# A change to a kernel

A Trainium2 kernel in raw Bass. Each change is traced through the code before it is run; then its result is given, and at the end why.

## The inputs

From the reference program:

~~~python
kernel_name = 'mk_vit_tower_d1_tok_img1024_r4_b8f14a'
~~~

The reference program's inputs, by name, type and shape:

~~~text
x: float32 [64, 3, 64, 64]
L0_tok_W: float32 [256, 768]
L0_tok_b: float32 [256]
L0_tok_pos_emb: float32 [16, 256]
L0_attn_W_DQ: float32 [128, 16]
L0_attn_W_UQ: float32 [16, 128]
L0_attn_W_DKV: float32 [256, 16]
L0_attn_W_UKV: float32 [32, 256]
L0_attn_W_QR: float32 [64, 16]
L0_attn_W_KR: float32 [64, 16]
L0_attn_W_O: float32 [16, 16]
L0_attn_q_norm_w: float32 [16]
L0_attn_k_norm_w: float32 [16]
L0_ffn_W1: float32 [4, 256, 1024]
L0_ffn_b1: float32 [4, 1024]
L0_ffn_W2: float32 [4, 1024, 256]
L0_ffn_b2: float32 [4, 256]
L0_ffn_Wu: float32 [256, 1]
L0_ffn_bu: float32 [1]
~~~

## The kernel

This version passes the check below. Parts that the changes do not touch are left out, as marked.

~~~python
from contextlib import ExitStack
import numpy as np
import concourse.bass as bass
from concourse import mybir
F32 = mybir.dt.float32
F32R = mybir.dt.float32r
ALU = mybir.AluOpType
ACT = mybir.ActivationFunctionType
AXX = mybir.AxisListType.X
P = 128
D = 256
NC_ = D // P
H, HD = 16, 16
HC = P // HD
T = 16
IMGS = 64
TOK = IMGS * T
GROUPS = TOK // P
GI = P // T
HALF_GROUPS = GROUPS // 2
HT = TOK // 2
KF = 768 // P
E = 4
FF = 1024
FC = FF // P
CLS = 4
LN_EPS = 1e-5
RMS_EPS = 1.1920929e-07
SCALE = HD ** -0.5
MASKED = -1e30
LN3 = float(np.log(3.0))
THRESH = [None, -LN3, 0.0, LN3]
XR = 3
UNITS = [(0, 0), (1, 0), (0, 1), (1, 1), (2, 0), (2, 1), (3, 0), (3, 1)]
STAGES = 8
STEPS = STAGES * HALF_GROUPS
SETUP = {}
# ... lines 38 to 42 left out
SETUP_W = _at
KEEP = {}
_at = 0
for _n, _w in (("pos", 256), ("wq", 256), ("wu", 256), ("b1", 32), ("bu", 1), ("ident", 128),
               ("block", HC), ("causal", T)):
    KEEP[_n] = (_at, _at + _w)
    _at += _w
KEEP_W = _at
def build(nc, x, wtok, setup, keep, w1, w2, b2, out, h2s, ws):
    with ExitStack() as ctx:
        def sb(name, shape, dt=F32):
            return ctx.enter_context(nc.sbuf_tensor(name, shape, dt))
        def sem(name):
            return ctx.enter_context(nc.semaphore(name))
        keep_sb = sb("keep_sb", [P, KEEP_W])
# ... lines 58 to 60 left out
        wbd = sb("wbd", [P, 4, P])
        u_sb = sb("u_sb", [P, 2, P])
        wqk = sb("wqk", [P, D])
# ... lines 64 to 75 left out
        hres = sb("hres", [P, 4, D])
        normed = sb("normed", [P, 4, D])
        kbuf = sb("kbuf", [P, 4, D])
        tbuf = sb("tbuf", [P, 4, 2, P])
        qkt = sb("qkt", [P, 4, 4, P])
        vx = sb("vx", [P, 4, H, HD + 1])
        bd = sb("bd", [P, 2, 2, HC, P])
        sq = bd[:, :, 0, :, :].rearrange("p r h t -> p r (h t)")[:, :, 0:2 * D].rearrange("p r (c f) -> p r c f", c=2)
        bnst = sb("bnst", [P, 4, 6])
        mv = sb("mv", [P, 2 * GROUPS, 2])
        ve = sb("ve", [P, 2 * GROUPS])
        rstd = sb("rstd", [P, 2 * GROUPS])
        neghalf = sb("neghalf", [P, 2 * H])
        ssq = sb("ssq", [P, 4, 2 * H])
        rinv = sb("rinv", [P, 4, 2 * H])
        mx = sb("mx", [P, 4, 2 * GI])
        rsum = sb("rsum", [P, 4, H])
        zr = sb("zr", [P, GROUPS])
# ... lines 94 to 96 left out
        wmix = sb("wmix", [P, GROUPS, 4])
        def kp(name):
            a, b = KEEP[name]
            return keep_sb[:, a:b]
        def st(name, rows=P):
            a, b = SETUP[name]
            return raw[0:rows, a:b]
        bank = [ctx.enter_context(nc.psum_tensor(f"bank{i}", [P, 512], F32)) for i in range(8)]
        projb = bank
        ld_keep, ld_setup, ld_wtok, ld_b2 = sem("ld_keep"), sem("ld_setup"), sem("ld_wtok"), sem("ld_b2")
# ... lines 107 to 112 left out
        setup_pe, setup_u, setup_done, ones_ready = sem("setup_pe"), sem("setup_u"), sem("setup_done"), sem("ones_ready")
        patch_done, hnt_done, proj_done, qkt_done = sem("patch_done"), sem("hnt_done"), sem("proj_done"), sem("qkt_done")
        score_done, pt_done, ctx_done, x2t_done = sem("score_done"), sem("pt_done"), sem("ctx_done"), sem("x2t_done")
        stats_ready, hn_ready, hnt_ready = sem("stats_ready"), sem("hn_ready"), sem("hnt_ready")
        sq_ready, v_ready, ssq_ready, rinv_ready = sem("sq_ready"), sem("v_ready"), sem("ssq_ready"), sem("rinv_ready")
        qk_ready, qkt_ready = sem("qk_ready"), sem("qkt_ready")
        qbd0_ready, qbd1_ready = sem("qbd0_ready"), sem("qbd1_ready")
        s_ready, p_ready, pt_ready = sem("s_ready"), sem("p_ready"), sem("pt_ready")
        pbd0_ready, pbd1_ready = sem("pbd0_ready"), sem("pbd1_ready")
        stats2_ready, x2_ready = sem("stats2_ready"), sem("x2_ready")
# ... lines 123 to 128 left out
        def wslots(m):
            s = (m // 2) % 2
            hi, lo = ((w2h, w2l) if m % 2 else (w1h, w1l))
            return (hi[s][:, :, :].rearrange("p a b -> p (a b)"), lo[s][:, :, :].rearrange("p a b -> p (a b)"))
        EARLY = {8 + i: (i // 4, i % 4) for i in range(16)}
# ... lines 134 to 145 left out
        def qbd(g, c):
            o = bd[:, g % 2, c, :, :].rearrange("p b (h q) -> p b h q", h=HC)
            a = qkt[:, g % 4, c, :].rearrange("p (b q) -> p b q", b=GI).unsqueeze(2).to_broadcast([P, GI, HC, T])
            m = kp("block").unsqueeze(1).unsqueeze(3).to_broadcast([P, GI, HC, T])
            return o, a, m
        def pbd(g, c):
            o = bd[:, g % 2, c, :, :].rearrange("p h (b q) -> p h b q", b=GI)
            a = tbuf[:, g % 4, c, :].rearrange("p (h q) -> p h q", h=HC).unsqueeze(2).to_broadcast([P, HC, GI, T])
            m = kp("block").unsqueeze(1).unsqueeze(3).to_broadcast([P, HC, GI, T])
            return o, a, m
        def wait_bd_free(eng, s, g):
            gg = g % 4
            if s == 3:
                if gg >= 2:
                    eng.wait_ge(score_done, g - 1)
                elif g >= 4:
                    eng.wait_ge(ctx_done, g - 1)
            elif gg < 2:
                eng.wait_ge(score_done, g + 3)
            else:
                eng.wait_ge(ctx_done, g - 1)
        block = ctx.enter_context(nc.Block())
        @block.sync
        def _(sp):
            def load_x(g):
                if g >= XR:
                    sp.wait_ge(patch_done, g - XR + 1)
                sp.dma_start(xt[:, g % XR, :, :], x[g]).then_inc(ld_x[g % XR], 16)
            def load_raw(m):
                if m == 0:
                    sp.wait_ge(setup_done, 1)
                else:
                    sp.wait_ge(wl_ready, 4 * m)
                e = m // 2
                if m % 2 == 0:
                    sp.dma_start(raw[:, :].rearrange("p (c f) -> p c f", c=NC_),
                                 w1[e].rearrange("(c p) f -> p c f", p=P)).then_inc(ld_raw, 16)
                else:
                    sp.dma_start(raw[:, :].rearrange("p (c f) -> p c f", c=FC),
                                 w2[e].rearrange("(c p) f -> p c f", p=P)).then_inc(ld_raw, 16)
            def load_acc(hf):
                for gg in range(4):
                    sp.wait_ge(st_h2[gg], 16 * (hf + 1))
                sp.wait_ge(st_w, 16 * (hf + 1))
                rows = h2s[hf * HT:(hf + 1) * HT, :].rearrange("(b j i) d -> j b i d", j=CLS, i=4)
                wrows = ws[hf * HT:(hf + 1) * HT, :].rearrange("(b j i) d -> j b i d", j=CLS, i=4)
                for j in range(CLS):
                    sp.dma_start(acc[:, hf * CLS + j, :], rows[j]).then_inc(ld_acc[hf], 16)
                    sp.dma_start(wcls[:, hf * CLS + j, :], wrows[j]).then_inc(ld_acc[hf], 16)
            sp.dma_start(keep_sb[:, :], keep).then_inc(ld_keep, 16)
            sp.dma_start(raw[:, 0:SETUP_W], setup).then_inc(ld_setup, 16)
            load_x(0)
# ... lines 198 to 207 left out
            load_x(6)
            load_raw(3)
# ... lines 210 to 222 left out
        def _(pe):
            ident = kp("ident")
            def mm(o, a, b, first, last, group=True):
                return pe.matmul(o, a, b, start=first, stop=last, skip_group_check=not group)
            def setup_products():
                pe.wait_ge(ld_keep, 16)
                pe.wait_ge(ld_setup, 16)
                for c in range(2):
                    r = mm(bank[5][:, c * P:(c + 1) * P], st("wuv", HD)[:, c * P:(c + 1) * P], st("wo", HD), True, True)
# ... lines 232 to 235 left out
                mm(bank[4][:, 2 * P:3 * P], st("wkr", 64), st("wqr", 64), True, True)
                pe.wait_ge(setup_u, 1)
                for c in range(2):
                    r = mm(bank[4][:, 3 * P:4 * P], st("wdkv")[:, c * P:(c + 1) * P], u_sb[:, c, :], c == 0, c == 1)
                r.then_inc(setup_pe, 1)
            def step(s, g):
                gg, base = g % 4, g - g % 4
                if s == 0:
                    pe.wait_ge(ld_x[g % XR], 16 * (g // XR + 1))
                    if g == 0:
                        pe.wait_ge(ld_wtok, 16)
                    if g >= 4:
                        pe.wait_ge(x2tl_ready, g - 3)
                    for c in range(KF):
                        r = mm(bank[gg][:, 0:D], xt[:, g % XR, c, :], wtok_sb[:, c, :], c == 0, c == KF - 1)
                    r.then_inc(patch_done, 1)
                elif s == 1:
                    pe.wait_ge(hn_ready, g + 1)
                    for c in range(NC_):
                        r = pe.transpose(bank[gg][:, c * P:(c + 1) * P], normed[:, gg, c * P:(c + 1) * P], ident)
                    r.then_inc(hnt_done, 1)
                elif s == 2:
                    if g == 0:
                        pe.wait_ge(setup_done, 1)
                    pe.wait_ge(hnt_ready, base + 2 * (gg % 2) + 2 if gg < 2 else g + 1)
                    if gg >= 2:
                        pe.wait_ge(qk_ready, g - 1)
                    for c in range(NC_):
                        r = mm(bank[2 * (g % 2) + c][:, :], tbuf[:, gg, c, :],
                               wbd[:, :, :].rearrange("p a b -> p (a b)"), True, True)
                    r.then_inc(proj_done, 1)
                elif s == 3:
                    pe.wait_ge(qk_ready, base + 3 + gg // 2)
                    for c in range(NC_):
                        pe.transpose(bank[gg][:, c * P:(c + 1) * P], normed[:, gg, c * P:(c + 1) * P], ident)
                    for c in range(NC_):
                        r = pe.transpose(bank[gg][:, (2 + c) * P:(3 + c) * P], kbuf[:, gg, c * P:(c + 1) * P], ident)
                    r.then_inc(qkt_done, 1)
                elif s == 4:
                    pe.wait_ge(qbd0_ready, g + 1)
                    pe.wait_ge(qbd1_ready, g + 1)
                    for c in range(NC_):
                        for b in range(GI):
                            o = (c * GI + b) * T
                            r = mm(bank[gg][:, o:o + T], bd[:, g % 2, c, b, :],
                                   qkt[:, gg, 2 + c, b * T:(b + 1) * T], True, True)
                    r.then_inc(score_done, 1)
                elif s == 5:
                    pe.wait_ge(p_ready, g + 1)
                    for c in range(NC_):
                        r = pe.transpose(bank[gg][:, c * P:(c + 1) * P], kbuf[:, gg, c * P:(c + 1) * P], ident)
                    r.then_inc(pt_done, 1)
                elif s == 6:
                    pe.wait_ge(pbd0_ready, g + 1)
                    pe.wait_ge(pbd1_ready, g + 1)
                    for h in range(H):
                        r = mm(bank[gg][:, h * (HD + 1):(h + 1) * (HD + 1)], bd[:, g % 2, h // HC, h % HC, :],
                               vx[:, gg, h, :], True, True)
                    r.then_inc(ctx_done, 1)
                else:
                    pe.wait_ge(x2_ready, g + 1)
                    for c in range(NC_):
                        r = pe.transpose(bank[gg][:, c * P:(c + 1) * P], normed[:, gg, c * P:(c + 1) * P], ident)
                    r.then_inc(x2t_done, 1)
            def layer1(n, fc):
                e, hf = UNITS[n]
                k = n * FC + fc
                if fc == 0:
                    pe.wait_ge(wl_ready, 4 * (2 * e + 1))
                    pe.wait_ge(x2tl_ready, 4 * (hf + 1))
                if k >= 2:
                    pe.wait_ge(hid_ready, k - 1)
                f = slice(fc * P, (fc + 1) * P)
                ps = bank[4 + k % 2]
# ... lines 310 to 314 left out
            def layer2(n, fc):
                e, hf = UNITS[n]
                if fc == 0:
                    pe.wait_ge(wl_ready, 4 * (2 * e + 2))
                    if n:
                        pe.wait_ge(acc_ready, 2 * n)
                pe.wait_ge(hidl_ready, n * FC + fc + 1)
                for j in range(CLS):
                    t = slice(j * P, (j + 1) * P)
# ... lines 324 to 341 left out
        def _(act):
            def step(s, g):
                gg = g % 4
                if s == 1:
                    act.wait_ge(hnt_done, g + 1)
                    act.activation(tbuf[:, gg, :, :], bank[gg][:, 0:D].rearrange("p (a b) -> p a b", a=2),
                                   ACT.Copy).then_inc(hnt_ready, 1)
                elif s == 2:
                    act.wait_ge(proj_done, g + 1)
                    if g >= 2:
                        act.wait_ge(ssq_ready, g - 1)
                    for c in range(NC_):
                        r = act.activation(sq[:, g % 2, c, :], bank[2 * (g % 2) + c][:, 0:2 * P], ACT.Square)
                    r.then_inc(sq_ready, 1)
                    if g == 0:
                        act.wait_ge(ones_ready, 1)
                    for c in range(NC_):
                        r = act.activation(vx[:, gg, c * HC:(c + 1) * HC, 0:HD],
                                           bank[2 * (g % 2) + c][:, 3 * P:4 * P].rearrange("p (h d) -> p h d", h=HC),
                                           ACT.Copy)
                    r.then_inc(v_ready, 1)
                elif s == 3:
                    act.wait_ge(qkt_done, g + 1)
                    act.activation(qkt[:, gg, :, :], bank[gg][:, :].rearrange("p (a b) -> p a b", a=4),
                                   ACT.Copy).then_inc(qkt_ready, 1)
                elif s == 4:
                    act.wait_ge(s_ready, g + 1)
                    act.activation(kbuf[:, gg, :], kbuf[:, gg, :], ACT.Exp).then_inc(p_ready, 1)
                elif s == 5:
                    act.wait_ge(pt_done, g + 1)
                    act.activation(tbuf[:, gg, :, :], bank[gg][:, 0:D].rearrange("p (a b) -> p a b", a=2),
                                   ACT.Copy).then_inc(pt_ready, 1)
                elif s == 6:
                    act.wait_ge(stats2_ready, g + 1)
                    act.dma_start(h2s[g * P:(g + 1) * P, :], hres[:, gg, :]).then_inc(st_h2[gg], 16)
                elif s == 7:
                    act.wait_ge(x2t_done, g + 1)
                    for c in range(NC_):
                        r = act.activation(
                            x2t_h[:, c, g // 4, :].rearrange("p (j g b i) -> p g b j i", j=CLS, g=4, i=4)[:, gg],
                            bank[gg][:, c * P:(c + 1) * P].rearrange("p (b j i) -> p b j i", j=CLS, i=4), ACT.Copy)
                    r.then_inc(x2th_ready, 1)
            def routing(hf):
                gs = slice(4 * hf, 4 * hf + 4)
                act.wait_ge(z_ready, hf + 1)
                act.activation(ez[:, gs], zt[:, gs], ACT.Exp, scale=-1.0).then_inc(ez_ready, 1)
                act.wait_ge(wmix_ready, hf + 1)
                act.dma_start(ws[hf * HT:(hf + 1) * HT, :].rearrange("(g p) i -> p g i", p=P),
                              wmix[:, gs, :]).then_inc(st_w, 16)
            def split_hi(m, quarter):
                act.wait_ge(ld_raw, 16 * (m + 1))
                wait_slot_free(act, m)
                f = slice(quarter * 512, (quarter + 1) * 512)
                act.activation(wslots(m)[0][:, f], raw[:, f], ACT.Copy).then_inc(wh_ready, 1)
            def hidden(n, fc):
                e, _ = UNITS[n]
                k = n * FC + fc
                act.wait_ge(l1_done, k + 1)
                if k >= 2:
                    act.wait_ge(hidl_ready, k - 1)
                b1 = kp("b1")[:, e * FC + fc:e * FC + fc + 1]
                act.activation(hid_h[:, fc, :], bank[4 + k % 2][:, :], ACT.Relu, bias=b1)
                act.activation(hid[:, k % 2, :], bank[4 + k % 2][:, :], ACT.Relu, bias=b1).then_inc(hid_ready, 1)
            for q in range(STEPS):
                step(q // 4, q % 4)
# ... lines 407 to 420 left out
        def _(pool):
            chained = [0]
            def link(ins):
                chained[0] += 1
                ins.then_inc(pool_chain, 1)
                pool.wait_ge(pool_chain, chained[0])
            def rsqrt(o, a, w):
                return pool.tensor_tensor(o, a, neghalf[:, 0:w], ALU.pow)
            def normalise(g, at, ready):
                gg = g % 4
                link(rsqrt(rstd[:, at:at + 1], ve[:, at:at + 1], 1))
                pool.tensor_scalar(normed[:, gg, :], hres[:, gg, :], mv[:, at, 0:1], rstd[:, at:at + 1],
                                   ALU.subtract, ALU.mult).then_inc(ready, 1)
            def spread(g, src, ready):
                pool.tensor_tensor(*src(g, 1), ALU.mult).then_inc(ready, 1)
            def step(s, g):
                gg = g % 4
                if s == 0:
                    pool.wait_ge(stats_ready, g + 1)
                    normalise(g, g, hn_ready)
                elif s == 2:
                    pool.wait_ge(ssq_ready, g + 1)
                    rsqrt(rinv[:, gg, :], ssq[:, gg, :], 2 * H).then_inc(rinv_ready, 1)
                elif s == 3:
                    pool.wait_ge(qkt_ready, g + 1)
                    wait_bd_free(pool, s, g)
                    spread(g, qbd, qbd1_ready)
                elif s == 5:
                    pool.wait_ge(pt_ready, g + 1)
                    wait_bd_free(pool, s, g)
                    spread(g, pbd, pbd1_ready)
                elif s == 6:
                    pool.wait_ge(stats2_ready, g + 1)
                    normalise(g, GROUPS + g, x2_ready)
            def split_lo(m, quarter):
                pool.wait_ge(wh_ready, 4 * m + quarter + 1)
                hi, lo = wslots(m)
                f = slice(quarter * 512, (quarter + 1) * 512)
                pool.tensor_tensor(lo[:, f], raw[:, f], hi[:, f].bitcast(F32), ALU.subtract).then_inc(wl_ready, 1)
            pool.memset(neghalf[:, :], -0.5).then_inc(ones_ready, 1)
            link(pool.memset(vx[:, :, :, :].rearrange("p a b c -> p (a b c)"), 1.0))
# ... lines 462 to 472 left out
        def _(dve):
            chained = [0]
            def link(ins):
                chained[0] += 1
                ins.then_inc(dve_chain, 1)
                dve.wait_ge(dve_chain, chained[0])
            def setup_weights():
                dve.wait_ge(setup_pe, 1)
                dve.tensor_copy(u_sb[:, :, :].rearrange("p a b -> p (a b)"), bank[5][:, 0:2 * P]).then_inc(setup_u, 1)
                dve.wait_ge(ld_keep, 16)
                link(dve.tensor_tensor(kp("pos"), kp("pos"), st("bias"), ALU.add))
                link(dve.tensor_tensor(wqk[:, :], kp("wq"), st("wk"), ALU.mult))
# ... lines 485 to 488 left out
                dve.tensor_tensor(wbd[:, 2, :], wbd[:, 2, :], kp("wq")[:, 0:P], ALU.mult).then_inc(setup_done, 1)
            def stats(gg, at):
                link(dve.bn_stats(bnst[:, gg, :], hres[:, gg, :]))
                link(dve.bn_aggr(mv[:, at, :], bnst[:, gg, :]))
                return dve.tensor_scalar(ve[:, at:at + 1], mv[:, at, 1:2], LN_EPS, None, ALU.add)
            def heads(ap):
                return ap.rearrange("p (h d) -> p h d", d=HD)
            def norm_qk(g):
                gg = g % 4
                dve.wait_ge(rinv_ready, g + 1)
                dve.wait_ge(v_ready, g + 1)
                for c in range(NC_):
                    ps = bank[2 * (g % 2) + c]
                    f = slice(c * P, (c + 1) * P)
                    r0 = 2 * HC * c
                    rb = rinv[:, gg, r0:r0 + 2 * HC].unsqueeze(2).to_broadcast([P, 2 * HC, HD])
                    dve.tensor_tensor(heads(normed[:, gg, f]), heads(ps[:, 0:P]), rb[:, 0:HC], ALU.mult)
                    r = dve.tensor_tensor(heads(kbuf[:, gg, f]), heads(ps[:, P:2 * P]), rb[:, HC:2 * HC], ALU.mult)
                link(r)
                link(dve.tensor_tensor(kbuf[:, gg, :], kbuf[:, gg, :], wqk[:, :], ALU.mult))
                for c in range(NC_):
                    f = slice(c * P, (c + 1) * P)
                    r = dve.tensor_tensor(kbuf[:, gg, f], kbuf[:, gg, f], bank[2 * (g % 2) + c][:, 2 * P:3 * P], ALU.add)
                r.then_inc(qk_ready, 1)
            def step(s, g):
                gg = g % 4
                if s == 0:
                    dve.wait_ge(patch_done, g + 1)
                    if g >= 4:
                        dve.wait_ge(st_h2[gg], 16)
                    link(dve.tensor_tensor(hres[:, gg, :], bank[gg][:, 0:D], kp("pos"), ALU.add))
                    stats(gg, g).then_inc(stats_ready, 1)
                elif s == 2:
                    dve.wait_ge(sq_ready, g + 1)
                    link(dve.tensor_reduce(ssq[:, gg, :], sq[:, g % 2, :, :].rearrange("p c (h d) -> p (c h) d", d=HD),
                                           AXX, ALU.add))
                    dve.tensor_scalar(ssq[:, gg, :], ssq[:, gg, :], 1.0 / HD, RMS_EPS, ALU.mult,
                                      ALU.add).then_inc(ssq_ready, 1)
                    if gg:
                        norm_qk(g - 1)
                    if gg == 3:
                        norm_qk(g)
                elif s == 3:
                    dve.wait_ge(qkt_ready, g + 1)
                    wait_bd_free(dve, s, g)
                    dve.tensor_tensor(*qbd(g, 0), ALU.mult).then_inc(qbd0_ready, 1)
                elif s == 4:
                    dve.wait_ge(score_done, g + 1)
                    sc = kbuf[:, gg, :].rearrange("p (a k) -> p a k", k=T)
                    link(dve.scalar_tensor_tensor(sc, bank[gg][:, 0:D].rearrange("p (a k) -> p a k", k=T), SCALE,
                                                  kp("causal").unsqueeze(1).to_broadcast([P, 2 * GI, T]),
                                                  ALU.mult, ALU.add))
                    link(dve.tensor_reduce(mx[:, gg, :], sc, AXX, ALU.max))
                    dve.tensor_tensor(sc, sc, mx[:, gg, :].unsqueeze(2).to_broadcast([P, 2 * GI, T]),
                                      ALU.subtract).then_inc(s_ready, 1)
                elif s == 5:
                    dve.wait_ge(pt_ready, g + 1)
                    wait_bd_free(dve, s, g)
                    dve.tensor_tensor(*pbd(g, 0), ALU.mult).then_inc(pbd0_ready, 1)
                elif s == 6:
                    dve.wait_ge(ctx_done, g + 1)
                    cx = bank[gg][:, 0:H * (HD + 1)].rearrange("p (h d) -> p h d", d=HD + 1)
                    link(dve.reciprocal(rsum[:, gg, :], cx[:, :, HD]))
                    link(dve.tensor_tensor(heads(kbuf[:, gg, :]), cx[:, :, 0:HD],
                                           rsum[:, gg, :].unsqueeze(2).to_broadcast([P, H, HD]), ALU.mult))
                    link(dve.tensor_tensor(hres[:, gg, :], hres[:, gg, :], kbuf[:, gg, :], ALU.add))
                    at = GROUPS + g
                    stats(gg, at).then_inc(stats2_ready, 1)
                    link(dve.scalar_tensor_tensor(kbuf[:, gg, :], hres[:, gg, :], mv[:, at, 0:1], kp("wu"),
                                                  ALU.subtract, ALU.mult, accum_out=zr[:, g:g + 1]))
                elif s == 7:
                    dve.wait_ge(x2th_ready, g + 1)
                    for c in range(NC_):
                        def cols(t):
                            return t[:, c, g // 4, :].rearrange("p (j g b i) -> p g b j i", j=CLS, g=4, i=4)[:, gg]
                        r = dve.tensor_tensor(cols(x2t_l), bank[gg][:, c * P:(c + 1) * P].rearrange(
                            "p (b j i) -> p b j i", j=CLS, i=4), cols(x2t_h).bitcast(F32), ALU.subtract)
                    r.then_inc(x2tl_ready, 1)
            def routing(hf):
                gs = slice(4 * hf, 4 * hf + 4)
                dve.wait_ge(x2_ready, 4 * (hf + 1))
                link(dve.tensor_tensor(zt[:, gs], zr[:, gs], rstd[:, GROUPS + 4 * hf:GROUPS + 4 * hf + 4], ALU.mult))
                dve.tensor_scalar(zt[:, gs], zt[:, gs], kp("bu"), None, ALU.add).then_inc(z_ready, 1)
                dve.wait_ge(ez_ready, hf + 1)
                link(dve.tensor_scalar(uu[:, gs], ez[:, gs], 1.0, None, ALU.add))
# ... lines 574 to 580 left out
            def hidden_lo(n, fc):
                k = n * FC + fc
                dve.wait_ge(hid_ready, k + 1)
                dve.tensor_tensor(hid_l[:, fc, :], hid[:, k % 2, :], hid_h[:, fc, :].bitcast(F32),
                                  ALU.subtract).then_inc(hidl_ready, 1)
            def mix(n):
                e, hf = UNITS[n]
                def w(j):
                    i = (e - j) % 4
                    return wcls[:, hf * CLS + j, i:i + 1]
# ... lines 591 to 623 left out
def kernel(**inputs):
# ... lines 625 to 631 left out
    at = {k[len("L0_attn_"):]: v for k, v in a.items() if k.startswith("L0_attn_")}
    def chunks(w):
        return w.reshape(2, P, -1).transpose(1, 0, 2).reshape(P, -1)
    def rows(v):
        return np.broadcast_to(v.reshape(1, -1), (P, v.size))
    f32 = np.float32
    setup = np.zeros((P, SETUP_W), f32)
    keep = np.zeros((P, KEEP_W), f32)
    def put(t, where, name, v):
        s = where[name][0]
        t[:v.shape[0], s:s + v.shape[1]] = v
    put(setup, SETUP, "wdq", np.tile(at["W_DQ"], (1, HC)))
    put(setup, SETUP, "wuq", np.tile(at["W_UQ"].T, (1, HC)))
    put(setup, SETUP, "wdkv", chunks(np.tile(at["W_DKV"], (1, HC))))
    put(setup, SETUP, "wuk", chunks(np.tile(at["W_UKV"][:HD].T, (1, HC))))
    put(setup, SETUP, "wkr", np.tile(at["W_KR"], (1, HC)))
    put(setup, SETUP, "wqr", np.tile(at["W_QR"], (1, HC)))
    put(setup, SETUP, "wuv", at["W_UKV"][HD:])
    put(setup, SETUP, "wo", np.tile(at["W_O"].T, (1, HC)))
    put(setup, SETUP, "wk", rows(np.tile(at["k_norm_w"], H)))
    put(setup, SETUP, "bias", rows(a["L0_tok_b"]))
    pos = a["L0_tok_pos_emb"].reshape(4, 4, D).transpose(1, 0, 2).reshape(T, D)
    put(keep, KEEP, "pos", np.tile(pos, (GI, 1)))
    put(keep, KEEP, "wq", rows(np.tile(at["q_norm_w"], H)))
# ... lines 656 to 668 left out
    aps = [nc.dram_tensor(n, v.shape, mybir.dt.from_np(v.dtype), kind="ExternalInput").ap() for n, v in arrays.items()]
    out = nc.dram_tensor("out", (IMGS, T, D), F32, kind="ExternalOutput").ap()
    h2s = nc.dram_tensor("h2_rows", (TOK, D), F32, kind="Internal").ap()
    ws = nc.dram_tensor("mix_rows", (TOK, 4), F32, kind="Internal").ap()
# ... lines 673 to 676 left out
~~~

## The check

Each version is built for the chip and then run in the instruction-level simulator with its race detector on. The run must end, and the outputs must be finite and agree with the reference within bounds. A version can fail by a data race, a semaphore race, a deadlock, NaN or inf, wrong values, a read of memory that it has not written, or a refusal by the build. The simulator fills memory that was never written with NaN and refuses most reads of bytes that still belong to an earlier tile. The race detector takes semaphore waits and drains, with what follows from them, as order. Queue order serves between TensorE's matmuls and transposes, except in the row-tile case below; on another engine it does not order a compute instruction's write after an earlier compute instruction's read, whatever the distance. It also counts as data races, when nothing orders them, two engines on one PSUM bank and 32-partition quadrant, reads included; two matmuls from different row tiles of one tiling mode into one bank and quadrant; and two Pool instructions in which different Q7 cores both read or both write the same 16 partitions, the cores being counted from each operand's start partition. A wait on an engine's compute instruction covers its earlier compute instructions. Most reads of SBUF or PSUM bytes last written under another tensor's name are refused, padding included.

## Change 1, to the kernel above

~~~diff
--- before.py
+++ after.py
@@ -4,6 +4,8 @@
 from concourse import mybir
 F32 = mybir.dt.float32
 F32R = mybir.dt.float32r
+BF16 = mybir.dt.bfloat16
+FP16 = mybir.dt.float16
 ALU = mybir.AluOpType
 ACT = mybir.ActivationFunctionType
 AXX = mybir.AxisListType.X
@@ -29,8 +31,9 @@
 SCALE = HD ** -0.5
 MASKED = -1e30
 LN3 = float(np.log(3.0))
+PARTS = [(0, 0), (0, 1), (0, 2), (1, 0), (1, 1)]
 THRESH = [None, -LN3, 0.0, LN3]
-XR = 3
+XR = 2
 UNITS = [(0, 0), (1, 0), (0, 1), (1, 1), (2, 0), (2, 1), (3, 0), (3, 1)]
 STAGES = 8
 STEPS = STAGES * HALF_GROUPS
@@ -44,7 +47,7 @@
 KEEP = {}
 _at = 0
 for _n, _w in (("pos", 256), ("wq", 256), ("wu", 256), ("b1", 32), ("bu", 1), ("ident", 128),
-               ("block", HC), ("causal", T)):
+               ("block", HC), ("causal", T), ("eps", 2)):
     KEEP[_n] = (_at, _at + _w)
     _at += _w
 KEEP_W = _at
@@ -59,8 +62,6 @@
         xt = sb("xt", [P, XR, KF, P])
         wtok_sb = sb("wtok_sb", [P, KF, D])
         wbd = sb("wbd", [P, 4, P])
-        u_sb = sb("u_sb", [P, 2, P])
-        wqk = sb("wqk", [P, D])
         b2_sb = sb("b2_sb", [P, E, D])
         w1h = [sb(f"w1h{i}", [P, NC_, FF], F32R) for i in range(2)]
         w1l = [sb(f"w1l{i}", [P, NC_, FF], F32R) for i in range(2)]
@@ -77,15 +78,17 @@
         normed = sb("normed", [P, 4, D])
         kbuf = sb("kbuf", [P, 4, D])
         tbuf = sb("tbuf", [P, 4, 2, P])
-        qkt = sb("qkt", [P, 4, 4, P])
-        vx = sb("vx", [P, 4, H, HD + 1])
-        bd = sb("bd", [P, 2, 2, HC, P])
-        sq = bd[:, :, 0, :, :].rearrange("p r h t -> p r (h t)")[:, :, 0:2 * D].rearrange("p r (c f) -> p r c f", c=2)
+        u_sb = tbuf[:, 3, :, :]
+        wqk = keep_sb[:, KEEP["wq"][0]:KEEP["wq"][1]]
+        sp16 = sb("sp16", [P, 4, 2, 2, P], FP16)
+        kt3 = sb("kt3", [P, 4, 3, 2, P], BF16)
+        v3 = sb("v3", [P, 4, 3, H, HD + 1], BF16)
+        bd = sb("bd", [P, 2, 4, HC, P], FP16)
+        sq = bd[:, :, :, :, :].rearrange("p r a h t -> p r (a h t)").bitcast(F32)[:, :, 0:2 * D].rearrange(
+            "p r (c f) -> p r c f", c=2)
         bnst = sb("bnst", [P, 4, 6])
         mv = sb("mv", [P, 2 * GROUPS, 2])
-        ve = sb("ve", [P, 2 * GROUPS])
         rstd = sb("rstd", [P, 2 * GROUPS])
-        neghalf = sb("neghalf", [P, 2 * H])
         ssq = sb("ssq", [P, 4, 2 * H])
         rinv = sb("rinv", [P, 4, 2 * H])
         mx = sb("mx", [P, 4, 2 * GI])
@@ -101,8 +104,10 @@
         def st(name, rows=P):
             a, b = SETUP[name]
             return raw[0:rows, a:b]
-        bank = [ctx.enter_context(nc.psum_tensor(f"bank{i}", [P, 512], F32)) for i in range(8)]
-        projb = bank
+        psum = ctx.enter_context(nc.psum_tensor("psum", [P, 8, 512], F32))
+        bank = [psum[:, i, :] for i in range(8)]
+        def proj_banks(g):
+            return psum[:, 2 * (g % 2):2 * (g % 2) + 2, :]
         ld_keep, ld_setup, ld_wtok, ld_b2 = sem("ld_keep"), sem("ld_setup"), sem("ld_wtok"), sem("ld_b2")
         ld_x = [sem(f"ld_x{i}") for i in range(XR)]
         ld_raw = sem("ld_raw")
@@ -113,13 +118,13 @@
         setup_pe, setup_u, setup_done, ones_ready = sem("setup_pe"), sem("setup_u"), sem("setup_done"), sem("ones_ready")
         patch_done, hnt_done, proj_done, qkt_done = sem("patch_done"), sem("hnt_done"), sem("proj_done"), sem("qkt_done")
         score_done, pt_done, ctx_done, x2t_done = sem("score_done"), sem("pt_done"), sem("ctx_done"), sem("x2t_done")
-        stats_ready, hn_ready, hnt_ready = sem("stats_ready"), sem("hn_ready"), sem("hnt_ready")
-        sq_ready, v_ready, ssq_ready, rinv_ready = sem("sq_ready"), sem("v_ready"), sem("ssq_ready"), sem("rinv_ready")
-        qk_ready, qkt_ready = sem("qk_ready"), sem("qkt_ready")
-        qbd0_ready, qbd1_ready = sem("qbd0_ready"), sem("qbd1_ready")
-        s_ready, p_ready, pt_ready = sem("s_ready"), sem("p_ready"), sem("pt_ready")
-        pbd0_ready, pbd1_ready = sem("pbd0_ready"), sem("pbd1_ready")
-        stats2_ready, x2_ready = sem("stats2_ready"), sem("x2_ready")
+        stats_ready, std_ready, hn_ready, hnt_ready = sem("stats_ready"), sem("std_ready"), sem("hn_ready"), sem("hnt_ready")
+        sq_ready, va_ready, vrest_ready, v_ready = sem("sq_ready"), sem("va_ready"), sem("vrest_ready"), sem("v_ready")
+        ssq_ready, rms_ready, qk_ready = sem("ssq_ready"), sem("rms_ready"), sem("qk_ready")
+        qka_ready, krest_ready, k_ready = sem("qka_ready"), sem("krest_ready"), sem("k_ready")
+        qbd_ready, pbd_ready = sem("qbd_ready"), sem("pbd_ready")
+        s_ready, p_ready, pta_ready = sem("s_ready"), sem("p_ready"), sem("pta_ready")
+        stats2_ready, std2_ready, x2_ready = sem("stats2_ready"), sem("std2_ready"), sem("x2_ready")
         x2th_ready, x2tl_ready = sem("x2th_ready"), sem("x2tl_ready")
         z_ready, ez_ready, wmix_ready = sem("z_ready"), sem("ez_ready"), sem("wmix_ready")
         wh_ready, wl_ready = sem("wh_ready"), sem("wl_ready")
@@ -143,16 +148,6 @@
                     eng.wait_ge(l1_done, FC * (n + 1))
                 else:
                     eng.wait_ge(l2_done, 2 * (n + 1))
-        def qbd(g, c):
-            o = bd[:, g % 2, c, :, :].rearrange("p b (h q) -> p b h q", h=HC)
-            a = qkt[:, g % 4, c, :].rearrange("p (b q) -> p b q", b=GI).unsqueeze(2).to_broadcast([P, GI, HC, T])
-            m = kp("block").unsqueeze(1).unsqueeze(3).to_broadcast([P, GI, HC, T])
-            return o, a, m
-        def pbd(g, c):
-            o = bd[:, g % 2, c, :, :].rearrange("p h (b q) -> p h b q", b=GI)
-            a = tbuf[:, g % 4, c, :].rearrange("p (h q) -> p h q", h=HC).unsqueeze(2).to_broadcast([P, HC, GI, T])
-            m = kp("block").unsqueeze(1).unsqueeze(3).to_broadcast([P, HC, GI, T])
-            return o, a, m
         def wait_bd_free(eng, s, g):
             gg = g % 4
             if s == 3:
@@ -205,8 +200,8 @@
             load_x(4)
             load_raw(2)
             load_x(5)
+            load_raw(3)
             load_x(6)
-            load_raw(3)
             load_acc(0)
             load_x(7)
             load_acc(1)
@@ -260,25 +255,28 @@
                     pe.wait_ge(hnt_ready, base + 2 * (gg % 2) + 2 if gg < 2 else g + 1)
                     if gg >= 2:
                         pe.wait_ge(qk_ready, g - 1)
+                        pe.wait_ge(vrest_ready, g - 1)
                     for c in range(NC_):
                         r = mm(bank[2 * (g % 2) + c][:, :], tbuf[:, gg, c, :],
                                wbd[:, :, :].rearrange("p a b -> p (a b)"), True, True)
                     r.then_inc(proj_done, 1)
                 elif s == 3:
                     pe.wait_ge(qk_ready, base + 3 + gg // 2)
+                    pe.wait_ge(vrest_ready, base + 3 + gg // 2)
                     for c in range(NC_):
                         pe.transpose(bank[gg][:, c * P:(c + 1) * P], normed[:, gg, c * P:(c + 1) * P], ident)
                     for c in range(NC_):
                         r = pe.transpose(bank[gg][:, (2 + c) * P:(3 + c) * P], kbuf[:, gg, c * P:(c + 1) * P], ident)
                     r.then_inc(qkt_done, 1)
                 elif s == 4:
-                    pe.wait_ge(qbd0_ready, g + 1)
-                    pe.wait_ge(qbd1_ready, g + 1)
+                    pe.wait_ge(qbd_ready, g + 1)
+                    pe.wait_ge(k_ready, g + 1)
                     for c in range(NC_):
                         for b in range(GI):
                             o = (c * GI + b) * T
-                            r = mm(bank[gg][:, o:o + T], bd[:, g % 2, c, b, :],
-                                   qkt[:, gg, 2 + c, b * T:(b + 1) * T], True, True)
+                            for n, (a, m) in enumerate(PARTS):
+                                r = mm(bank[gg][:, o:o + T], bd[:, g % 2, 2 * a + c, b, :],
+                                       kt3[:, gg, m, c, b * T:(b + 1) * T], n == 0, n == len(PARTS) - 1)
                     r.then_inc(score_done, 1)
                 elif s == 5:
                     pe.wait_ge(p_ready, g + 1)
@@ -286,11 +284,13 @@
                         r = pe.transpose(bank[gg][:, c * P:(c + 1) * P], kbuf[:, gg, c * P:(c + 1) * P], ident)
                     r.then_inc(pt_done, 1)
                 elif s == 6:
-                    pe.wait_ge(pbd0_ready, g + 1)
-                    pe.wait_ge(pbd1_ready, g + 1)
+                    pe.wait_ge(pbd_ready, g + 1)
+                    pe.wait_ge(v_ready, g + 1)
                     for h in range(H):
-                        r = mm(bank[gg][:, h * (HD + 1):(h + 1) * (HD + 1)], bd[:, g % 2, h // HC, h % HC, :],
-                               vx[:, gg, h, :], True, True)
+                        c, hc = h // HC, h % HC
+                        for n, (a, m) in enumerate(PARTS):
+                            r = mm(bank[gg][:, h * (HD + 1):(h + 1) * (HD + 1)], bd[:, g % 2, 2 * a + c, hc, :],
+                                   v3[:, gg, m, h, :], n == 0, n == len(PARTS) - 1)
                     r.then_inc(ctx_done, 1)
                 else:
                     pe.wait_ge(x2_ready, g + 1)
@@ -340,39 +340,46 @@
                     layer2(n, fc)
         @block.scalar
         def _(act):
+            def two(ap):
+                return ap.rearrange("p (a b) -> p a b", a=2)
+            def std(at, ready, wait):
+                act.wait_ge(*wait)
+                act.activation(rstd[:, at:at + 1], mv[:, at, 1:2], ACT.Sqrt, bias=kp("eps")[:, 0:1]).then_inc(ready, 1)
             def step(s, g):
                 gg = g % 4
-                if s == 1:
+                if s == 0:
+                    if g == 0:
+                        act.wait_ge(ld_keep, 16)
+                    std(g, std_ready, (stats_ready, g + 1))
+                elif s == 1:
                     act.wait_ge(hnt_done, g + 1)
-                    act.activation(tbuf[:, gg, :, :], bank[gg][:, 0:D].rearrange("p (a b) -> p a b", a=2),
-                                   ACT.Copy).then_inc(hnt_ready, 1)
+                    act.activation(tbuf[:, gg, :, :], two(bank[gg][:, 0:D]), ACT.Copy).then_inc(hnt_ready, 1)
                 elif s == 2:
                     act.wait_ge(proj_done, g + 1)
                     if g >= 2:
                         act.wait_ge(ssq_ready, g - 1)
-                    for c in range(NC_):
-                        r = act.activation(sq[:, g % 2, c, :], bank[2 * (g % 2) + c][:, 0:2 * P], ACT.Square)
-                    r.then_inc(sq_ready, 1)
+                    ps = proj_banks(g)
+                    act.activation(sq[:, g % 2, :, :], ps[:, :, 0:2 * P], ACT.Square).then_inc(sq_ready, 1)
                     if g == 0:
                         act.wait_ge(ones_ready, 1)
-                    for c in range(NC_):
-                        r = act.activation(vx[:, gg, c * HC:(c + 1) * HC, 0:HD],
-                                           bank[2 * (g % 2) + c][:, 3 * P:4 * P].rearrange("p (h d) -> p h d", h=HC),
-                                           ACT.Copy)
-                    r.then_inc(v_ready, 1)
+                    act.activation(v3[:, gg, 0, :, 0:HD].rearrange("p (c h) d -> p c h d", c=NC_),
+                                   ps[:, :, 3 * P:4 * P].rearrange("p c (h d) -> p c h d", h=HC),
+                                   ACT.Copy).then_inc(va_ready, 1)
+                    act.wait_ge(ssq_ready, g + 1)
+                    act.activation(rinv[:, gg, :], ssq[:, gg, :], ACT.Sqrt, scale=1.0 / HD,
+                                   bias=kp("eps")[:, 1:2]).then_inc(rms_ready, 1)
                 elif s == 3:
                     act.wait_ge(qkt_done, g + 1)
-                    act.activation(qkt[:, gg, :, :], bank[gg][:, :].rearrange("p (a b) -> p a b", a=4),
-                                   ACT.Copy).then_inc(qkt_ready, 1)
+                    act.activation(sp16[:, gg, 0, :, :], two(bank[gg][:, 0:D]), ACT.Copy)
+                    act.activation(kt3[:, gg, 0, :, :], two(bank[gg][:, D:2 * D]), ACT.Copy).then_inc(qka_ready, 1)
                 elif s == 4:
                     act.wait_ge(s_ready, g + 1)
                     act.activation(kbuf[:, gg, :], kbuf[:, gg, :], ACT.Exp).then_inc(p_ready, 1)
                 elif s == 5:
                     act.wait_ge(pt_done, g + 1)
-                    act.activation(tbuf[:, gg, :, :], bank[gg][:, 0:D].rearrange("p (a b) -> p a b", a=2),
-                                   ACT.Copy).then_inc(pt_ready, 1)
+                    act.activation(sp16[:, gg, 0, :, :], two(bank[gg][:, 0:D]), ACT.Copy).then_inc(pta_ready, 1)
                 elif s == 6:
-                    act.wait_ge(stats2_ready, g + 1)
+                    std(GROUPS + g, std2_ready, (stats2_ready, g + 1))
                     act.dma_start(h2s[g * P:(g + 1) * P, :], hres[:, gg, :]).then_inc(st_h2[gg], 16)
                 elif s == 7:
                     act.wait_ge(x2t_done, g + 1)
@@ -424,41 +431,25 @@
                 chained[0] += 1
                 ins.then_inc(pool_chain, 1)
                 pool.wait_ge(pool_chain, chained[0])
-            def rsqrt(o, a, w):
-                return pool.tensor_tensor(o, a, neghalf[:, 0:w], ALU.pow)
-            def normalise(g, at, ready):
-                gg = g % 4
-                link(rsqrt(rstd[:, at:at + 1], ve[:, at:at + 1], 1))
-                pool.tensor_scalar(normed[:, gg, :], hres[:, gg, :], mv[:, at, 0:1], rstd[:, at:at + 1],
-                                   ALU.subtract, ALU.mult).then_inc(ready, 1)
-            def spread(g, src, ready):
-                pool.tensor_tensor(*src(g, 1), ALU.mult).then_inc(ready, 1)
             def step(s, g):
                 gg = g % 4
-                if s == 0:
-                    pool.wait_ge(stats_ready, g + 1)
-                    normalise(g, g, hn_ready)
-                elif s == 2:
-                    pool.wait_ge(ssq_ready, g + 1)
-                    rsqrt(rinv[:, gg, :], ssq[:, gg, :], 2 * H).then_inc(rinv_ready, 1)
+                if s == 2:
+                    pool.wait_ge(vrest_ready, g + 1)
+                    rest = tbuf[:, gg, :, :].rearrange("p c (h d) -> p (c h) d", d=HD)
+                    link(pool.tensor_copy(v3[:, gg, 1, :, 0:HD], rest))
+                    pool.tensor_tensor(v3[:, gg, 2, :, 0:HD], rest, v3[:, gg, 1, :, 0:HD], ALU.subtract).then_inc(v_ready, 1)
                 elif s == 3:
-                    pool.wait_ge(qkt_ready, g + 1)
-                    wait_bd_free(pool, s, g)
-                    spread(g, qbd, qbd1_ready)
-                elif s == 5:
-                    pool.wait_ge(pt_ready, g + 1)
-                    wait_bd_free(pool, s, g)
-                    spread(g, pbd, pbd1_ready)
-                elif s == 6:
-                    pool.wait_ge(stats2_ready, g + 1)
-                    normalise(g, GROUPS + g, x2_ready)
+                    pool.wait_ge(krest_ready, g + 1)
+                    rest = kbuf[:, gg, :].rearrange("p (c t) -> p c t", c=NC_)
+                    link(pool.tensor_copy(kt3[:, gg, 1, :, :], rest))
+                    pool.tensor_tensor(kt3[:, gg, 2, :, :], rest, kt3[:, gg, 1, :, :], ALU.subtract).then_inc(k_ready, 1)
             def split_lo(m, quarter):
                 pool.wait_ge(wh_ready, 4 * m + quarter + 1)
                 hi, lo = wslots(m)
                 f = slice(quarter * 512, (quarter + 1) * 512)
                 pool.tensor_tensor(lo[:, f], raw[:, f], hi[:, f].bitcast(F32), ALU.subtract).then_inc(wl_ready, 1)
-            pool.memset(neghalf[:, :], -0.5).then_inc(ones_ready, 1)
-            link(pool.memset(vx[:, :, :, :].rearrange("p a b c -> p (a b c)"), 1.0))
+            link(pool.memset(v3[:, :, :, :, :].rearrange("p a b h d -> p (a b h d)"), 0.0))
+            pool.memset(v3[:, :, 0, :, HD:HD + 1], 1.0).then_inc(ones_ready, 1)
             for q in range(STEPS):
                 step(q // 4, q % 4)
                 if q in EARLY:
@@ -478,38 +469,57 @@
                 dve.wait_ge(dve_chain, chained[0])
             def setup_weights():
                 dve.wait_ge(setup_pe, 1)
-                dve.tensor_copy(u_sb[:, :, :].rearrange("p a b -> p (a b)"), bank[5][:, 0:2 * P]).then_inc(setup_u, 1)
+                dve.tensor_copy(u_sb, bank[5][:, 0:2 * P].rearrange("p (a b) -> p a b", a=2)).then_inc(setup_u, 1)
                 dve.wait_ge(ld_keep, 16)
                 link(dve.tensor_tensor(kp("pos"), kp("pos"), st("bias"), ALU.add))
-                link(dve.tensor_tensor(wqk[:, :], kp("wq"), st("wk"), ALU.mult))
                 dve.wait_ge(setup_pe, 2)
                 link(dve.tensor_tensor(wbd[:, :, :].rearrange("p n (h d) -> p n h d", h=HC),
                                        bank[4][:, :].rearrange("p (n h d) -> p n h d", n=4, h=HC),
                                        kp("block").unsqueeze(1).unsqueeze(3).to_broadcast([P, 4, HC, HD]), ALU.mult))
-                dve.tensor_tensor(wbd[:, 2, :], wbd[:, 2, :], kp("wq")[:, 0:P], ALU.mult).then_inc(setup_done, 1)
+                link(dve.tensor_tensor(wbd[:, 2, :], wbd[:, 2, :], kp("wq")[:, 0:P], ALU.mult))
+                dve.tensor_tensor(wqk, kp("wq"), st("wk"), ALU.mult).then_inc(setup_done, 1)
             def stats(gg, at):
                 link(dve.bn_stats(bnst[:, gg, :], hres[:, gg, :]))
-                link(dve.bn_aggr(mv[:, at, :], bnst[:, gg, :]))
-                return dve.tensor_scalar(ve[:, at:at + 1], mv[:, at, 1:2], LN_EPS, None, ALU.add)
+                return dve.bn_aggr(mv[:, at, :], bnst[:, gg, :])
+            def normalise(g, at, std, ready):
+                gg = g % 4
+                dve.wait_ge(std, g + 1)
+                link(dve.reciprocal(rstd[:, at:at + 1], rstd[:, at:at + 1]))
+                dve.tensor_scalar(normed[:, gg, :], hres[:, gg, :], mv[:, at, 0:1], rstd[:, at:at + 1],
+                                  ALU.subtract, ALU.mult).then_inc(ready, 1)
+            def late(g, last_step):
+                if g % 4:
+                    last_step(g - 1)
+                if g % 4 == 3:
+                    last_step(g)
+            def spread_queries(g):
+                a = sp16[:, g % 4, :, :, :].rearrange("p s c (b q) -> p (s c) b q", q=T)
+                for h in range(HC):
+                    r = dve.tensor_scalar(bd[:, g % 2, :, :, h * T:(h + 1) * T], a, kp("block")[:, h:h + 1], None, ALU.mult)
+                r.then_inc(qbd_ready, 1)
+            def spread_probabilities(g):
+                a = sp16[:, g % 4, :, :, :].rearrange("p s c (h q) -> p (s c) h q", q=T)
+                for b in range(GI):
+                    r = dve.tensor_scalar(bd[:, g % 2, :, :, b * T:(b + 1) * T], a, kp("block")[:, b:b + 1], None, ALU.mult)
+                r.then_inc(pbd_ready, 1)
             def heads(ap):
                 return ap.rearrange("p (h d) -> p h d", d=HD)
+            def chunked_heads(ap):
+                return ap.rearrange("p c (h d) -> p c h d", d=HD)
             def norm_qk(g):
                 gg = g % 4
-                dve.wait_ge(rinv_ready, g + 1)
-                dve.wait_ge(v_ready, g + 1)
-                for c in range(NC_):
-                    ps = bank[2 * (g % 2) + c]
-                    f = slice(c * P, (c + 1) * P)
-                    r0 = 2 * HC * c
-                    rb = rinv[:, gg, r0:r0 + 2 * HC].unsqueeze(2).to_broadcast([P, 2 * HC, HD])
-                    dve.tensor_tensor(heads(normed[:, gg, f]), heads(ps[:, 0:P]), rb[:, 0:HC], ALU.mult)
-                    r = dve.tensor_tensor(heads(kbuf[:, gg, f]), heads(ps[:, P:2 * P]), rb[:, HC:2 * HC], ALU.mult)
-                link(r)
-                link(dve.tensor_tensor(kbuf[:, gg, :], kbuf[:, gg, :], wqk[:, :], ALU.mult))
-                for c in range(NC_):
-                    f = slice(c * P, (c + 1) * P)
-                    r = dve.tensor_tensor(kbuf[:, gg, f], kbuf[:, gg, f], bank[2 * (g % 2) + c][:, 2 * P:3 * P], ALU.add)
-                r.then_inc(qk_ready, 1)
+                ps = proj_banks(g)
+                dve.wait_ge(rms_ready, g + 1)
+                link(dve.reciprocal(rinv[:, gg, :], rinv[:, gg, :]))
+                rb = rinv[:, gg, :].rearrange("p (c a h) -> p c a h", c=NC_, a=2).unsqueeze(4).to_broadcast(
+                    [P, NC_, 2, HC, HD])
+                qn = normed[:, gg, :].rearrange("p (c h d) -> p c h d", c=NC_, d=HD)
+                kn = kbuf[:, gg, :].rearrange("p (c h d) -> p c h d", c=NC_, d=HD)
+                kn2 = kbuf[:, gg, :].rearrange("p (c f) -> p c f", c=NC_)
+                link(dve.tensor_tensor(kn, chunked_heads(ps[:, :, P:2 * P]), rb[:, :, 1], ALU.mult))
+                dve.tensor_tensor(qn, chunked_heads(ps[:, :, 0:P]), rb[:, :, 0], ALU.mult)
+                link(dve.tensor_tensor(kbuf[:, gg, :], kbuf[:, gg, :], wqk, ALU.mult))
+                dve.tensor_tensor(kn2, kn2, ps[:, :, 2 * P:3 * P], ALU.add).then_inc(qk_ready, 1)
             def step(s, g):
                 gg = g % 4
                 if s == 0:
@@ -518,20 +528,24 @@
                         dve.wait_ge(st_h2[gg], 16)
                     link(dve.tensor_tensor(hres[:, gg, :], bank[gg][:, 0:D], kp("pos"), ALU.add))
                     stats(gg, g).then_inc(stats_ready, 1)
+                    late(g, lambda n: normalise(n, n, std_ready, hn_ready))
                 elif s == 2:
                     dve.wait_ge(sq_ready, g + 1)
-                    link(dve.tensor_reduce(ssq[:, gg, :], sq[:, g % 2, :, :].rearrange("p c (h d) -> p (c h) d", d=HD),
-                                           AXX, ALU.add))
-                    dve.tensor_scalar(ssq[:, gg, :], ssq[:, gg, :], 1.0 / HD, RMS_EPS, ALU.mult,
-                                      ALU.add).then_inc(ssq_ready, 1)
-                    if gg:
-                        norm_qk(g - 1)
-                    if gg == 3:
-                        norm_qk(g)
+                    dve.tensor_reduce(ssq[:, gg, :], sq[:, g % 2, :, :].rearrange("p c (h d) -> p (c h) d", d=HD),
+                                      AXX, ALU.add).then_inc(ssq_ready, 1)
+                    dve.wait_ge(va_ready, g + 1)
+                    dve.tensor_tensor(chunked_heads(tbuf[:, gg, :, :]), chunked_heads(proj_banks(g)[:, :, 3 * P:4 * P]),
+                                      v3[:, gg, 0, :, 0:HD].rearrange("p (c h) d -> p c h d", c=NC_),
+                                      ALU.subtract).then_inc(vrest_ready, 1)
+                    late(g, norm_qk)
                 elif s == 3:
-                    dve.wait_ge(qkt_ready, g + 1)
+                    dve.wait_ge(qka_ready, g + 1)
+                    b2v = bank[gg][:, :].rearrange("p (n c t) -> p n c t", n=2, c=NC_)
+                    dve.tensor_tensor(kbuf[:, gg, :].rearrange("p (c t) -> p c t", c=NC_), b2v[:, 1], kt3[:, gg, 0, :, :],
+                                      ALU.subtract).then_inc(krest_ready, 1)
+                    link(dve.tensor_tensor(sp16[:, gg, 1, :, :], b2v[:, 0], sp16[:, gg, 0, :, :], ALU.subtract))
                     wait_bd_free(dve, s, g)
-                    dve.tensor_tensor(*qbd(g, 0), ALU.mult).then_inc(qbd0_ready, 1)
+                    spread_queries(g)
                 elif s == 4:
                     dve.wait_ge(score_done, g + 1)
                     sc = kbuf[:, gg, :].rearrange("p (a k) -> p a k", k=T)
@@ -542,9 +556,11 @@
                     dve.tensor_tensor(sc, sc, mx[:, gg, :].unsqueeze(2).to_broadcast([P, 2 * GI, T]),
                                       ALU.subtract).then_inc(s_ready, 1)
                 elif s == 5:
-                    dve.wait_ge(pt_ready, g + 1)
+                    dve.wait_ge(pta_ready, g + 1)
+                    link(dve.tensor_tensor(sp16[:, gg, 1, :, :], bank[gg][:, 0:D].rearrange("p (c t) -> p c t", c=NC_),
+                                           sp16[:, gg, 0, :, :], ALU.subtract))
                     wait_bd_free(dve, s, g)
-                    dve.tensor_tensor(*pbd(g, 0), ALU.mult).then_inc(pbd0_ready, 1)
+                    spread_probabilities(g)
                 elif s == 6:
                     dve.wait_ge(ctx_done, g + 1)
                     cx = bank[gg][:, 0:H * (HD + 1)].rearrange("p (h d) -> p h d", d=HD + 1)
@@ -553,9 +569,12 @@
                                            rsum[:, gg, :].unsqueeze(2).to_broadcast([P, H, HD]), ALU.mult))
                     link(dve.tensor_tensor(hres[:, gg, :], hres[:, gg, :], kbuf[:, gg, :], ALU.add))
                     at = GROUPS + g
-                    stats(gg, at).then_inc(stats2_ready, 1)
-                    link(dve.scalar_tensor_tensor(kbuf[:, gg, :], hres[:, gg, :], mv[:, at, 0:1], kp("wu"),
-                                                  ALU.subtract, ALU.mult, accum_out=zr[:, g:g + 1]))
+                    r = stats(gg, at)
+                    r.then_inc(stats2_ready, 1)
+                    dve.wait_ge(stats2_ready, g + 1)
+                    dve.scalar_tensor_tensor(kbuf[:, gg, :], hres[:, gg, :], mv[:, at, 0:1], kp("wu"),
+                                             ALU.subtract, ALU.mult, accum_out=zr[:, g:g + 1])
+                    late(g, lambda n: normalise(n, GROUPS + n, std2_ready, x2_ready))
                 elif s == 7:
                     dve.wait_ge(x2th_ready, g + 1)
                     for c in range(NC_):
@@ -650,6 +669,7 @@
     put(setup, SETUP, "wo", np.tile(at["W_O"].T, (1, HC)))
     put(setup, SETUP, "wk", rows(np.tile(at["k_norm_w"], H)))
     put(setup, SETUP, "bias", rows(a["L0_tok_b"]))
+    put(keep, KEEP, "eps", np.broadcast_to(np.array([LN_EPS, RMS_EPS], f32), (P, 2)))
     pos = a["L0_tok_pos_emb"].reshape(4, 4, D).transpose(1, 0, 2).reshape(T, D)
     put(keep, KEEP, "pos", np.tile(pos, (GI, 1)))
     put(keep, KEEP, "wq", rows(np.tile(at["q_norm_w"], H)))
~~~

### Trace

1. The diff in order.
- BF16, FP16 and PARTS are added. XR goes 3→2 (`xt`, `ld_x`), and KEEP gains "eps" with 2 columns.
- `u_sb` becomes `tbuf[:, 3]`, and `wqk` becomes the "wq" columns of `keep_sb`.
- `qkt`, `vx`, `ve` and `neghalf` go. `sp16`, `kt3`, `v3` and an fp16 `bd` come, and `sq` becomes a bitcast view of `bd`.
- PSUM is one tensor `[P, 8, 512]`, with `proj_banks`. Semaphores are renamed.
- `load_raw(3)` moves before `load_x(6)`.
- PE: five-term products in stages 4 and 6, plus `vrest_ready` waits.
- ACT: `std` by Sqrt, RMS by Sqrt, hi parts. Pool: low parts of v and k. DVE: reciprocals, normalisation, remainders, spreads.
- The host writes eps.

2. Space per partition.
- Freed: xt 3072, u_sb 1024, wqk 1024, qkt 8192, vx 4352, ve 64, neghalf 128, in all 17856 B.
- Added: sp16 4096, kt3 6144, v3 6528, eps 8, in all 16776 B.
- `bd` stays at 16384 B. The kernel shrinks by 1080 B.

3. Loads with XR=2. `load_x(g)` waits `patch_done >= g - 1`, which is group g-2, the last user of that slot. PE waits `16 * (g // 2 + 1)`, which matches. `load_x(6)` now needs patch_done 5, a second-half step. Would weight chunks starve behind it? EARLY needs raw chunk 3 at q=20..23, and `load_raw(3)` (wl_ready 12) is now queued first, so no cycle forms there. `load_acc(0)` now sits behind patch_done 5; the interleaving of the second half is left out, as is the position of `wtok`. `load_x(7)` needs patch_done 6, which depends on x5 only.

4. Setup aliases. `wbd[:, 2]` reads "wq" under a link, and only then does `dve.tensor_tensor(wqk, kp("wq"), st("wk"), ...)` overwrite it and raise setup_done, so `raw` is not reloaded too soon. DVE reads wqk in norm_qk after setup_done → PE projection → ACT → rms_ready. `u_sb` in tbuf[3] is read by PE in setup, and ACT first writes tbuf[3] after hnt_done 4. Any PE setup issued before that transpose is covered; the call's place is left out, but stage 2 needs setup_done.

5. Stage 0. bn_aggr raises stats_ready; ACT waits g+1, takes sqrt(var+eps) into rstd and raises std_ready. It waited `ld_keep` at g=0, so eps is present. DVE at step 1 normalises group 0: `dve.wait_ge(std, 1)`, linked reciprocal, tensor_scalar. Step 3 does groups 2 and 3. PE's hn_ready 1 comes from DVE step (0,1), which needs patch_done 2, issued earlier by PE. No cycle.

6. Stage 2, banks. For g=0 ACT reads banks 0 and 1 (Square, then v copy) and raises va_ready 1. DVE reads those banks only after `dve.wait_ge(va_ready, g + 1)`, and ACT's remaining Sqrt reads SBUF. ACT g=1 reads banks 2 and 3. PE g=2 rewrites 0 and 1 after qk_ready 1 and vrest_ready 1. norm_qk(0) runs in DVE step 1 after rms_ready 1, and DVE step 1 first needs proj_done 2, which has no qk wait. g=3 needs qk_ready 2 from step 2. The two-bank reads have three free dimensions, as wbd already uses; the Trainium skill says one instruction may read several PSUM banks.

7. Does ACT/DVE handshaking cycle? ACT: square, v copy, wait ssq_ready g+1. DVE: reduce needs only sq_ready. It closes.

8. `sq` on `bd`. Per slot 512 fp32 = 1024 fp16 = index a=0 exactly. spread_queries(0) overwrites what DVE's reduce for group 2 read. Queue order would not be enough, but qka_ready 1 comes after ACT's `act.wait_ge(ssq_ready, g + 1)` for g up to 3. In the second half ACT writes sq at g=4 after proj_done 5, behind PE's context products of groups 0..3.

9. v3. Pool zeroes all of it, links, sets the ones column of part 0, then ones_ready; ACT writes after that. Parts 1 and 2 keep a zero last column, so the denominator is the sum of p parts times one. Pool's link separates v3[1] write from its read. v_ready covers ACT's part through vrest_ready and va_ready. `tbuf` remainder overwrites PE's projection input only after proj_done.

10. Stage 3. ACT writes sp16[0] and kt3[0]; the increment on the second covers the first. DVE then reads the bank, writes kbuf (PE's transpose is done via qkt_done), raises krest_ready, and links sp16[1]. wait_bd_free: g=2 waits score_done 1, slot 0's user; g=4 waits ctx_done 3, group 2. PE stage 4 waits qbd_ready and k_ready, so all bank readers have finished. DVE's later kbuf scores follow score_done, hence k_ready, hence Pool's reads.

11. Spread layout. Old: `o[p,b,h,q] = a[p,b,q]*block[p,h]`. New: `bd[:, g%2, :, :, h*T:(h+1)*T]` is [P,4,8,16] against (s c)=4, b, q times block column h. Same, and index `2 * a + c` matches the (s c) order. Eight slices fill all 128 columns, so no unwritten byte is multiplied. Probabilities swap the roles in the same way.

12. Accumulation. Each 16- or 17-column region gets five consecutive matmuls, start on n==0, stop on n==4. A later region's start clears bits of the bank, not data, and no earlier region is still open, so sums survive. FP16 stationary with BF16 moving: the Trainium skill does not say this mix is refused; it stays a residual risk.

13. Precision. q is RMS-normalised, at most 4, and p at most 1, so fp16 does not overflow; two fp16 parts give about 22 bits. k and v have three bf16 parts. The dropped term (1,2) is tiny. -1e30 stays in fp32 kbuf.

14. Stages 5 to 7. sp16[0] is rewritten after pt_done, behind PE's scores, which waited for the spread. g=0 spreads after score_done 3, group 2. At stage 6 DVE waits its own stats2_ready before reading mv. zr is no longer linked, but routing waits x2_ready 4, raised by a later DVE instruction. rstd there is already inverted. The hres store still follows stats2_ready inside `std`.

15. Shapes in norm_qk: rinv splits (c a h)=2·2·8, matching 16 sums per chunk with q first. ACT's `scale=1.0 / HD` plus eps replaces the old affine. Pool touches only SBUF, and its operands all start at partition 0.

16. Weighing. No certain fault appears. The riskiest access is `sq` over `bd`, closed by `act.wait_ge(ssq_ready, g + 1)`. Mixed 16-bit matmul operands and the unseen second-half interleaving with later loads remain. The forecast is that the version passes.

Verdict before the run: it passes the check (chance of passing: 77 in 100).

### Result

The version passed the check.

## Why change 1 passed

A near version deadlocked:

~~~text
DeadlockException: Deadlock detected!
simulate(): machine quiescent with 27 timeline(s) still parked — deadlock:
  core 0 I-3066: parked on SemWait { wait: SyncWait { sync_type: semaphore, id: 106, ant_name: Some("ld_raw"), wait_mode: sem_ge_imm, wait_value: Some(64), wait_reg: None }, receive_overhead_ns: 8 }
  core 0 I-3567: parked on SemWait { wait: SyncWait { sync_type: semaphore, id: 154, ant_name: Some("wh_ready"), wait_mode: sem_ge_imm, wait_value: Some(13), wait_reg: None }, receive_overhead_ns: 35 }
[cut]
~~~

From that version to this one:

~~~diff
--- before.py
+++ after.py
@@ -201,6 +201,6 @@
             load_raw(2)
             load_x(5)
+            load_raw(3)
             load_x(6)
-            load_raw(3)
             load_acc(0)
             load_x(7)
~~~

The fragile place is the sync queue, where `XR = 2` raises the wait of `load_x(6)` to `patch_done` 6 - 2 + 1 = 5, meaning group 4. At `XR = 3` it was 4, which group 3 supplies in the first half, so the passing kernel could keep `load_x(6)` ahead of `load_raw(3)`.

In the near version the raw load sits behind that wait. I-3066 is parked on `ld_raw` 64 = 16 * (3 + 1), the wait in `split_hi` for m = 3. I-3567 is parked on `wh_ready` 13 = 4 * 3 + 0 + 1, the wait in `split_lo`. `EARLY` places m = 3 at q = 20 to 23. Group 4's patch products need `pe.wait_ge(x2tl_ready, g - 3)`, so `x2tl_ready` 1, and ACT's stage 7 starts only at q = 28. Hence `load_x(6)` waits for PE, PE for ACT, ACT for `load_raw(3)`, and the raw load for `load_x(6)`. The message names the first two waits; the rest of the cycle is likely, read from the code.

Putting `load_raw(3)` first leaves it only `wl_ready` 12, which chunks 0 to 2 supply by q = 19. `load_x(5)`, still ahead of it, needs `patch_done` 4, a first-half value. The rule comes from the code: a queue issues in order, so one blocked wait holds every later load.

On a chip. No chip run of this version is shown, and a pass in the simulator leaves that open.

The trace in hindsight. Step 3 decided it: it computed `patch_done` 5 as a second-half step and saw that `load_raw(3)` is queued first.

Step 3 is false in "needs patch_done 6, which depends on x5 only": `patch_done` 6 also needs group 4's patch, and group 5's own patch waits for `x2tl_ready` 2.

Step 6 is false in "The two-bank reads have three free dimensions": the Square read `ps[:, :, 0:2 * P]` has two.

Step 16 names `sq` over `bd` as riskiest; the near run shows the load order was a real break.

The pass settles, for this checker, the FP16 by BF16 matmul doubt and the second-half loads. Steps 3, 4 and 8 leaned on the unprinted PE order or load positions.

To carry over. When a ring of load buffers shrinks, recompute the wait of each load on that queue and check that no load queued behind it is needed to produce the awaited value.
